# A change to a kernel

A Trainium2 kernel in raw Bass. Each change is traced through the code before it is run; then its result is given, and at the end why.

## The inputs

The reference program's inputs, by name, type and shape:

~~~text
x: float32 [4096, 128]
adj: float32 [4096, 4096]
L0_gnn_W1: float32 [128, 128]
L0_gnn_b1: float32 [128]
L0_gnn_W2: float32 [128, 128]
L0_gnn_b2: float32 [128]
L1_gnn_ff0_w: float32 [2, 128, 128]
L1_gnn_ff1_w: float32 [2, 128, 128]
L1_gnn_attn_w: float32 [2, 256]
L1_gnn_g1: float32 [128]
L1_gnn_b1: float32 [128]
L1_gnn_g2: float32 [128]
L1_gnn_b2: float32 [128]
~~~

## The kernel

This version passes the check below. Parts that the changes do not touch are left out, as marked.

~~~python
from contextlib import ExitStack
import concourse.bass as bass
from concourse import mybir
F32 = mybir.dt.float32
BF16 = mybir.dt.bfloat16
U8 = mybir.dt.uint8
I32 = mybir.dt.int32
ALU = mybir.AluOpType
ACT = mybir.ActivationFunctionType
AX_X = mybir.AxisListType.X
P = 128
GW = 512
BPG = GW // P
WIDE = 1024
JB = 2
RING = 4
SLOPE = 0.01
WINDOW = 48.0
LN_EPS = 1e-5
TINY = 1e-30
class Count:
    def __init__(self, turn, step, start):
        self.turn, self.step, self.start = turn, step, start
    def __mul__(self, by):
        return Count(self.turn, self.step * by, self.start * by)
    def __add__(self, more):
        return Count(self.turn, self.step, self.start + more)
    def __sub__(self, less):
        return self + -less
def at_turn(count):
    if isinstance(count, Count):
        assert count.start >= 0, count.start
        return count.turn * count.step + count.start
    return count
def bcast(column, n):
    return column.unsqueeze(2).broadcast_to([column.shape[0], column.shape[1], n])
def build(nc, t, out):
    N, C = t["x"].shape
    K = t["ff0"].shape[0]
    B = N // P
    NG = N // GW
    NI = B // RING
    SN = 2
    G = N // WIDE
    GB = WIDE // P
    NC = B // JB
    TS = 4
    assert C == P and K == 2 and RING == BPG and NI > 3 and NG == 8 and G == 4 and NC == 16
    mask_dram = nc.dram_tensor("mask", [B, P, N], U8).ap()
    s_dram = nc.dram_tensor("s_src", [K, N], F32).ap()
    ctx = ExitStack()
    with ctx:
        block_scope = ctx
        def sb(name, shape, dtype, scope=None):
            return (scope or block_scope).enter_context(nc.sbuf_tensor(name, shape, dtype))
        def sem(name):
            return block_scope.enter_context(nc.semaphore(name))
        W = sb("W", [P, 4, B, C], F32)
        Z0, X1, Z1, ACC = range(4)
# ... lines 60 to 68 left out
        mixed = sb("mixed", [P, K, 2 * C + 1], F32)
# ... lines 70 to 73 left out
        y_bias = sb("y_bias", [P, K, C], F32)
        half = sb("half", [P, B], F32)
# ... lines 76 to 97 left out
        factor = sb("factor", [P, B], F32)
# ... lines 99 to 105 left out
        rs = sb("rs", [P, GB], F32)
        fin_bn = sb("fin_bn", [P, GB, 6], F32)
        fin_mv = sb("fin_mv", [P, GB, 2], F32)
        fin_scale = sb("fin_scale", [P, GB], F32)
        fin_shift = sb("fin_shift", [P, GB], F32)
# ... lines 111 to 135 left out
        T = sb("T", [P, TS, JB, WIDE], F32)
        mring = sb("mring", [P, TS, JB, WIDE], U8)
        Yw = sb("Yw", [P, B, C], F32)
        Rrow = sb("Rrow", [P, 2, WIDE], F32)
        A = sb("A", [P, B, 2 * C + 1], F32)
        numS = sb("numS", [P, WIDE], F32)
        mix = sb("mix", [P, GB, 2, C], F32)
        squares = sb("squares", [P, GB, C], F32)
        final = sb("final", [P, GB, C], F32)
        ps = ctx.enter_context(nc.psum_tensor("ps", [P, 8, GW], F32))
        def sems(names):
            return [sem(name) for name in names.split()]
        x_loaded = [sem(f"x_loaded{k}") for k in range(NG)]
# ... lines 149 to 170 left out
        row_in, row_capped, row_ready, relu_made, t_made, chunk_done = sems(
            "row_in row_capped row_ready relu_made t_made chunk_done")
        ref_step, drop_ready, factor_ready, kept = sems("ref_step drop_ready factor_ready kept")
        num_copied, fold_done, fold_read, inv_ready, att_made, squared, rs_step, rs_ready = sems(
            "num_copied fold_done fold_read inv_ready att_made squared rs_step rs_ready")
        y_scaled, y_ready, exp_y_ready, elu_low, elu_ready, sum_ready = sems(
            "y_scaled y_ready exp_y_ready elu_low elu_ready sum_ready")
        fin_stats, fin_moments, fin_step, fin_scaled, fin_shifted, out_ready, stored = sems(
            "fin_stats fin_moments fin_step fin_scaled fin_shifted out_ready stored")
        act_gate, dve_gate, pool_gate, sp_gate = sems("act_gate dve_gate pool_gate sp_gate")
        adj_rows = t["adj"].rearrange("(b p) n -> b p n", p=P)
        adj_cols = t["adjT"].rearrange("(b p) n -> b p n", p=P)
        out_v = out.rearrange("(b p) c -> p b c", p=P)
        def block_of(tensor, b):
            return tensor[:, bass.ds(b, 1), :].rearrange("p o n -> p (o n)")
        def row_of(tensor, g):
            return tensor[:, bass.ds(g * GW, GW)]
        def bank(g):
            return ps[:, bass.ds(g, 1), :].rearrange("p o n -> p (o n)")
        def dram_block(tensor, b):
            return tensor[bass.ds(b, 1), :, :].rearrange("o p n -> (o p) n")
        def group(k):
            return slice(k * BPG, (k + 1) * BPG)
        def cols(k, n=P):
            return slice(k * n, (k + 1) * n)
        FIRST = [(w1[:, :], t["W1"]), (b1bc[:, :], t["b1"].partition_broadcast(P)),
                 (b2bc[:, :], t["b2"].partition_broadcast(P))]
        CONSTS = [
# ... lines 199 to 205 left out
        ALL_CONSTS = 16 * len(CONSTS)
        ALL_FIRST = 16 * len(FIRST)
        ROW_CREDIT, COL_CREDIT = 2, RING
        STORE_CREDIT = 16
        MASK_CREDIT = B + COL_CREDIT
        AHEAD = LATE = 2
        ROUNDS = NI - 2
        FIRST_TURNS = [(u, B - RING + u) for u in range(RING)] + [(u, u) for u in range(AHEAD)]
        LAG = 2
        ROW_FROM = [max(0, b - LAG + 1) for b in range(B)]
        MAX_PASSES = 1 << 12
        STATS, MOMENTS, SHIFT = 1, 2, 3
        TURN = SHIFT + 1
        ZR = B // 2
        Z_EARLY = 8
        PHASE = NC
        def more_passes(eng):
            eng.wait_ge(npass_ready, 1)
            return eng.value_load(npass[0:1, 0:1], min_val=0, max_val=MAX_PASSES)
        def head_slice(tensor, h):
            return tensor[:, bass.ds(h, 1), :].rearrange("p o n -> p (o n)")
        def blocks_of(k, part=None):
            lo = k * GB + (0 if part is None else part * BPG)
            return slice(lo, lo + (GB if part is None else BPG))
        def half_of(part):
            return slice(part * BPG, (part + 1) * BPG)
        def mixed_half(part, which):
            return mix[:, half_of(part), bass.ds(which, 1), :].rearrange("p b o c -> p b (o c)")
        def plane(which, blocks):
            return W[:, bass.ds(which, 1), blocks, :].rearrange("p o b c -> p (o b) c")
        block = ctx.enter_context(nc.Block())
        @block.sync
        def _(sp):
            sp.wait_ge(x_loaded[NG // 2], 16)
            for b in range(B):
                u, lo = b % RING, ROW_FROM[b] * P
                sp.wait_ge(rowsum_done, b + 1)
                sp.dma_start(rowbuf[:, u % 2, lo:], adj_rows[b, :, lo:]).then_inc(row_loaded[u % 2], 16)
                sp.wait_ge(pe_block, b + 1)
                if b >= RING:
                    sp.wait_ge(colacc_done, b - RING + 1)
                sp.dma_start(colbuf[:, u, :], adj_cols[b, :, :]).then_inc(col_loaded[u], 16)
            sp.wait_ge(colacc_done, B - LAG)
            for u in range(AHEAD):
                sp.wait_ge(rowsum_done, B + ROW_CREDIT)
                sp.dma_start(rowbuf[:, u, :], dram_block(adj_cols, u)).then_inc(row_loaded[u], 16)
            def reload(u, b, turn):
                sp.wait_ge(pe_block, turn + (1 + MASK_CREDIT))
                sp.wait_ge(mask_made, turn + (1 + MASK_CREDIT))
                sp.dma_start(colbuf[:, u, :], dram_block(adj_cols, b)).then_inc(col_loaded[u], 16)
            for u in range(RING):
                reload(u, AHEAD + u, u)
# ... lines 258 to 262 left out
            def source_row(h, g):
                sp.dma_start(Rrow[:, g % 2, :], s_dram[bass.ds(h, 1), cols(g, WIDE)].rearrange("o n -> (o n)").partition_broadcast(P))\
                    .then_inc(row_in, 16)
            def store(f, k):
                sp.wait_ge(out_ready, at_turn(f + 1))
                sp.dma_start(out_v[:, blocks_of(k), :], final[:, :, :]).then_inc(stored, 16)
            def phase(q, g, next_h, f):
                for c in range(NC):
                    sp.wait_ge(t_made, at_turn(q * (G * NC) + (g * NC + c + 1)))
                    sp.dma_start(mring[:, c % TS, :, :],
                                 mask_dram[cols(c, JB), :, cols(g, WIDE)].rearrange("b p n -> p b n"))\
                        .then_inc(mask_loaded[c % TS], 16)
                    if c == 6:
                        if not (isinstance(q, int) and g == 0):
                            sp.wait_ge(relu_made, at_turn(q * (G * NC) + g * NC))
                        source_row(next_h, (g + 1) % G)
                    if c == NC - 1 and f is not None:
                        store(f, (g - 2) % G)
            sp.wait_ge(agg_done, 2 * NG)
            for s in range(SN):
                sp.wait_ge(mask_stored[s], 16 * (B // SN) + STORE_CREDIT)
            sp.sem_inc(stored, 16)
            sp.wait_ge(s_stored, 16)
            source_row(0, 0)
            n = None
            for g in range(G):
                if g == G - 1:
                    more = more_passes(sp)
                phase(0, g, 0 if g < G - 1 else (more == 0), None)
            with sp.Fori(0, more * 2 + 1) as turn:
                q = Count(turn, 1, 1)
                for g in range(G):
                    phase(q, g, (turn >= more) if g < G - 1 else (turn + 1 >= more), q * G + (g - G))
            last_phase = Count(more, 2 * G, 2 * G - 1)
            store(last_phase - 3, G - 2)
            store(last_phase - 2, G - 1)
            sp.wait_ge(stored, at_turn(last_phase * 16))
            sp.sem_inc(sp_gate, 1)
        @block.gpsimd
        def _(pool):
            pool.memset(ident[:, :], 0.0).then_inc(ident_ready, 1)
            pool.memset(half[:, :], -0.5).then_inc(ident_ready, 1)
            pool.wait_ge(ident_ready, 2)
            pool.affine_select(out=ident[:, :], in_=ident[:, :], compare_op=ALU.not_equal, fill=1.0, base=0,
                               pattern=[[-1, P]], channel_multiplier=1).then_inc(ident_ready, 1)
            pool.wait_ge(ident_ready, 3)
            pool.tensor_copy(ident_u8[:, :], ident[:, :]).then_inc(ident_ready, 1)
            pool.memset(keeps[:, 0:1], 1.0).then_inc(consts_ready, 1)
            pool.memset(keeps[:, 1:2], 0.0).then_inc(consts_ready, 1)
            pool.memset(mixed[:, :, 2 * C:2 * C + 1], 1.0 / C).then_inc(consts_ready, 1)
            pool.wait_ge(first_loaded, ALL_FIRST)
            for k in range(NG):
# ... lines 315 to 329 left out
            def pstep(instruction):
                done[0] += 1
                instruction.then_inc(pool_step, 1)
                pool.wait_ge(pool_step, done[0])
            for k in range(NG):
                pool.wait_ge(moments_ready, k + 1)
                pstep(pool.tensor_scalar(rstd[:, group(k)], mv[:, group(k), 1], LN_EPS, 1.0, ALU.add, ALU.mult))
                pool.tensor_tensor(rstd[:, group(k)], rstd[:, group(k)], half[:, group(k)], ALU.pow).then_inc(scale_ready, 1)
                pool.wait_ge(scale_ready, k + 1)
                r = r2[:, group(k)]
                pstep(pool.tensor_tensor(r, rstd[:, group(k)], rstd[:, group(k)], ALU.mult))
                pstep(pool.tensor_tensor(r, r, mv[:, group(k), 1], ALU.mult))
                pstep(pool.tensor_scalar(r, r, LN_EPS, 1.0, ALU.add, ALU.mult))
                pool.tensor_tensor(r, r, half[:, group(k)], ALU.pow).then_inc(r2_ready, 1)
            pool.wait_ge(span_ready, 1)
            pool.partition_all_reduce(top[:, :], span[:, :], P, bass.bass_isa.ReduceOp.max).then_inc(top_ready, 1)
            def row_scale(m, part):
                u = m * 2 + part
                pool.wait_ge(squared, at_turn(u + 1))
                pool.sem_inc(pool_gate, 1)
                pool.tensor_scalar(rs[:, half_of(part)], sumsq[:, half_of(part)], 1.0 / C, LN_EPS, ALU.mult, ALU.add)\
                    .then_inc(rs_step, 1)
                pool.wait_ge(rs_step, at_turn(u + 1))
                pool.tensor_tensor(rs[:, half_of(part)], rs[:, half_of(part)], half[:, 0:BPG], ALU.pow).then_inc(rs_ready, 1)
            def final_scale(f):
                pool.wait_ge(fin_moments, at_turn(f + 1))
                pool.sem_inc(pool_gate, 1)
                pool.tensor_scalar(fin_scale[:, :], fin_mv[:, :, 1], LN_EPS, 1.0, ALU.add, ALU.mult).then_inc(fin_step, 1)
                pool.wait_ge(fin_step, at_turn(f + 1))
                pool.tensor_tensor(fin_scale[:, :], fin_scale[:, :], half[:, 0:GB], ALU.pow).then_inc(fin_scaled, 1)
            for g in range(1, G):
                for part in range(2):
# ... lines 362 to 364 left out
                q = Count(turn, 1, 1)
                for g in range(G):
                    final_scale(q * G + (g - G))
                    for part in range(2):
                        row_scale(q * G + (g - 1), part)
            last_phase = Count(more, 2 * G, 2 * G - 1)
            final_scale(last_phase - 3)
            for part in range(2):
                row_scale(last_phase, part)
            final_scale(last_phase - 2)
        @block.scalar
        def _(act):
            for dst, src in FIRST:
                act.dma_start(dst, src).then_inc(first_loaded, 16)
            for k in range(NG):
                act.dma_start(x1[:, group(k), :], t["x"].rearrange("(b p) c -> p b c", p=P)[:, group(k), :])\
                    .then_inc(x_loaded[k], 16)
            for s in range(SN):
                act.sem_inc(mask_stored[s], STORE_CREDIT)
            for i in range(NG + 1):
                k = i
                if k < NG:
                    act.wait_ge(xT_done, k + 1)
                    act.activation(xT0[:, cols(k, GW)], ps[:, k, :], ACT.Copy).then_inc(xT_ready, 1)
                k = i - 1
                if k >= 0:
# ... lines 391 to 395 left out
            for b in range(B):
                act.wait_ge(row_loaded[b % 2], 16 * (b // 2 + 1))
                row = rowbuf[:, b % 2, ROW_FROM[b] * P:]
                act.activation(row, row, ACT.Copy, accum_out=rowpart[:, b % 2:b % 2 + 1]).then_inc(rowsum_done, 1)
                act.wait_ge(deg_ready, b + 1)
                act.activation(small[:, 3:4], small[:, 1:2], ACT.Sqrt).then_inc(root_ready, 1)
# ... lines 402 to 407 left out
            for head in range(K):
                at = (1 - head) * C
                act.activation(mixed[:, head, at:at + C], ps[:, 0, cols(head)], ACT.Copy).then_inc(weights_read, 1)
            act.activation(wa[:, :], ps[:, 0, K * C:K * (C + 2)], ACT.Copy).then_inc(weights_read, 1)
            act.wait_ge(g_ready, NG)
            def supply(turn, u, b, tile):
                act.wait_ge(pe_block, turn + (MASK_CREDIT - 1))
                act.activation(stat[:, u, :], block_of(xw_g, b), ACT.Copy).then_inc(g_copied, 1)
                act.wait_ge(mask_made, turn + (1 + MASK_CREDIT))
                act.dma_start(dram_block(mask_dram, b), mtile[:, tile, :]).then_inc(mask_stored[tile], 16)
# ... lines 418 to 441 left out
            def read_z(r):
                act.wait_ge(z_done, r + 1)
                act.activation(W[:, Z0:Z1 + 1:2, 2 * r:2 * r + 2, :],
                               ps[:, 4 + r % 4, :].rearrange("p (b h c) -> p h b c", b=2, h=K), ACT.Copy).then_inc(z_read, 1)
# ... lines 446 to 451 left out
            def turn_weights(q):
                if not isinstance(q, int):
                    act.wait_ge(relu_made, at_turn(q * (G * NC)))
                act.wait_ge(below_ready, at_turn(q + 1))
                act.activation(ratio[:, :], below[:, :], ACT.Exp, scale=1.0 - SLOPE)
                act.activation(weight[:, :], below[:, :], ACT.Exp, scale=SLOPE).then_inc(exp_ready, 1)
                act.wait_ge(exp_ready, at_turn(q + 1))
            def exp_row(ph, slot):
                act.wait_ge(row_capped, at_turn(ph + 1))
                act.activation(Rrow[:, slot, :], Rrow[:, slot, :], ACT.Exp, scale=1.0 - SLOPE).then_inc(row_ready, 1)
            def relus(q, g, c):
                at = q * (G * NC) + (g * NC + c)
                act.wait_ge(chunk_done, at_turn(at + 1))
                if c == 0:
                    act.wait_ge(row_ready, at_turn(q * G + (g + 1)))
                for j in range(JB):
                    last = act.activation(T[:, c % TS, j, :], Rrow[:, g % 2, :], ACT.Relu,
                                          scale=ratio[:, c * JB + j:c * JB + j + 1], bias=small[:, 8:9])
                last.then_inc(relu_made, 1)
            def exp_factor(q, g):
                act.wait_ge(drop_ready, at_turn(q * G + (g - G + 1)))
                act.activation(factor[:, blocks_of(g)], drop[:, :], ACT.Exp).then_inc(factor_ready, 1)
            def copy_sums(m, k):
                act.wait_ge(chunk_done, at_turn(m * NC + (NC + TS)))
                if not (isinstance(m, int) and m == 0):
                    act.wait_ge(fold_done, at_turn(m * 2))
                lo = (k % 2) * 2
                act.activation(numS[:, :], ps[:, lo:lo + 2, :].rearrange("p a n -> p (a n)"), ACT.Copy).then_inc(num_copied, 1)
            def square(m, h, part):
                u = m * 2 + part
                act.wait_ge(att_made, at_turn(u + 1))
                act.sem_inc(act_gate, 1)
                for i in range(part * BPG, (part + 1) * BPG):
                    last = act.activation(squares[:, i, :], mix[:, i, bass.ds(1 - h, 1), :].rearrange("p o c -> p (o c)"),
                                          ACT.Square, accum_out=sumsq[:, i:i + 1])
                last.then_inc(squared, 1)
            def scale_y(m, h, part):
                u = m * 2 + part
                act.wait_ge(rs_ready, at_turn(u + 1))
                act.sem_inc(act_gate, 1)
                for i in range(part * BPG, (part + 1) * BPG):
                    last = act.activation(mix[:, i, bass.ds(1 - h, 1), :].rearrange("p o c -> p (o c)"),
                                          mix[:, i, bass.ds(h, 1), :].rearrange("p o c -> p (o c)"),
                                          ACT.Copy, scale=rs[:, i:i + 1])
                last.then_inc(y_scaled, 1)
            def exp_y(m, h, part):
                u = m * 2 + part
                act.wait_ge(y_ready, at_turn(u + 1))
                act.sem_inc(act_gate, 1)
                act.activation(mixed_half(part, h), mixed_half(part, 1 - h), ACT.Exp, scale=float(K)).then_inc(exp_y_ready, 1)
            def final_rows(f, k, dst, part):
                if part == 0:
                    act.wait_ge(fin_shifted, at_turn(f + 1))
                    act.wait_ge(stored, at_turn(f * 16 + 16))
                    act.sem_inc(act_gate, 1)
                for i in range(part * BPG, (part + 1) * BPG):
                    last = act.activation(final[:, i, :], W[:, bass.ds(dst, 1), k * GB + i, :].rearrange("p o c -> p (o c)"),
                                          ACT.Identity, scale=fin_scale[:, i:i + 1], bias=fin_shift[:, i:i + 1])
                if part == 1:
                    last.then_inc(out_ready, 1)
            def ending(s, m, h, k, finish):
                if s == 4:
                    copy_sums(m, k)
                if s in (11, 15):
                    square(m, h, (s - 11) // 4)
                if s in (12, 16):
                    scale_y(m, h, (s - 12) // 4)
                if s in (14, 18):
                    exp_y(m, h, (s - 14) // 4)
                if s in (25, 26) and finish:
                    final_rows(m - 2, k, ACC - 3 * h, s - 25)
# ... lines 523 to 540 left out
                        relus(q, g, c)
                        if c == 8:
                            exp_factor(q, g)
                        if c == 13:
                            exp_row(q * G + (g + 1), (g + 1) % 2)
                        for back in (2, 1):
                            h = (turn >= more) if g >= back else (turn > more)
                            ending(c + PHASE * (back - 1), q * G + (g - back), h, (g - back) % G, True)
            last_phase = Count(more, 2 * G, 2 * G - 1)
            for s in range(2 * PHASE):
                if s < PHASE:
                    ending(s + PHASE, last_phase - 1, 1, G - 2, True)
                ending(s, last_phase, 1, G - 1, True)
        @block.vector
        def _(v):
            v.sem_inc(rowsum_done, ROW_CREDIT)
            v.sem_inc(mask_made, MASK_CREDIT)
            v.sem_inc(t_made, TS)
            v.memset(zeros[:, :], 0.0).then_inc(zeros_ready, 1)
            v.memset(small[:, 8:9], -1.0).then_inc(zeros_ready, 1)
            v.wait_ge(ident_ready, 4)
            DS = 7
            def add_columns(b):
                lo, u = (b + LAG) * P, b % RING
                if b == 0:
                    v.wait_ge(xw_done, NG)
                    v.tensor_copy(colacc[:, lo:], colbuf[:, u, lo:]).then_inc(colacc_done, 1)
                else:
                    v.wait_ge(colacc_done, b)
                    v.tensor_tensor(colacc[:, lo:], colacc[:, lo:], colbuf[:, u, lo:], ALU.add).then_inc(colacc_done, 1)
# ... lines 571 to 638 left out
            def add_self(block, b):
                own = block[:, bass.ds(b * P, P)]
                v.tensor_tensor(own, own, ident[:, :], ALU.add).then_inc(own_ready, 1)
            def make_mask(turn, block, b, tile, stored):
                v.wait_ge(mask_stored[tile], stored)
                v.tensor_scalar(mtile[:, tile, :], block, 0.0, None, ALU.is_gt).then_inc(tile_step, 1)
                v.wait_ge(tile_step, turn + 1)
                own = mtile[:, tile, bass.ds(b * P, P)]
                v.tensor_tensor(own, own, ident_u8[:, :], ALU.max).then_inc(mask_made, 1)
# ... lines 648 to 665 left out
            def stats(k):
                v.wait_ge(rows_ready, k + 1)
                for b in range(k * BPG, (k + 1) * BPG):
                    last = v.bn_stats(bn[:, b, :], x1[:, b, :])
                last.then_inc(stats_ready, 1)
            def moments(k):
                v.wait_ge(stats_ready, k + 1)
                for b in range(k * BPG, (k + 1) * BPG):
                    last = v.bn_aggr(mv[:, b, :], bn[:, b, :])
                last.then_inc(moments_ready, 1)
# ... lines 676 to 708 left out
            def set_window(q, h):
                v.tensor_scalar(gref[:, LO:LO + 1], gref[:, CUR:CUR + 1], -WINDOW, None, ALU.add).then_inc(gref_step, 1)
                v.tensor_scalar(below[:, :], head_slice(st, 2 + h), gref[:, CUR:CUR + 1], 0.0, ALU.subtract, ALU.min)\
                    .then_inc(below_ready, 1)
            def set_inside(q, h, stage):
                if stage == 0:
                    v.tensor_scalar(inside[:, :], head_slice(st, 2 + h), gref[:, CUR:CUR + 1], None, ALU.is_le)\
                        .then_inc(inside_step, 1)
                else:
                    v.wait_ge(inside_step, at_turn(q * 2 + 1))
                    v.wait_ge(gref_step, at_turn(q * 2 + 2))
                    v.scalar_tensor_tensor(out=inside[:, :], in0=head_slice(st, 2 + h), scalar=gref[:, LO:LO + 1],
                                           in1=inside[:, :], op0=ALU.is_gt, op1=ALU.mult).then_inc(inside_step, 1)
            def cap_row(ph, slot):
                v.wait_ge(row_in, at_turn(ph * 16 + 16))
                v.tensor_scalar(Rrow[:, slot, :], Rrow[:, slot, :], gref[:, CUR:CUR + 1], WINDOW, ALU.add, ALU.min)\
                    .then_inc(row_capped, 1)
            def weigh_weights(q):
                v.wait_ge(exp_ready, at_turn(q + 1))
                v.wait_ge(inside_step, at_turn(q * 2 + 2))
                v.tensor_tensor(weight[:, :], weight[:, :], inside[:, :], ALU.mult).then_inc(weigh_step, 1)
                v.wait_ge(weigh_step, at_turn(q * 2 + 1))
                v.tensor_tensor(r2w[:, :], weight[:, :], r2[:, :], ALU.mult).then_inc(weigh_step, 1)
                v.wait_ge(weigh_step, at_turn(q * 2 + 2))
            def weigh(q, c):
                if not isinstance(q, int):
                    v.wait_ge(chunk_done, at_turn(q * (G * NC) + (c + 1 + TS - NC)))
                for b in range(c * JB, (c + 1) * JB):
                    last = v.tensor_scalar(Yw[:, b, :], x1[:, b, :], r2w[:, b:b + 1], weight[:, b:b + 1],
                                           ALU.mult, ALU.add)
                last.then_inc(yw_ready, 1)
            def mask(q, g, c):
                at = q * (G * NC) + (g * NC + c)
                v.wait_ge(mask_loaded[c % TS], at_turn(q * (G * NC // TS * 16) + (g * (NC // TS) + c // TS + 1) * 16))
                v.wait_ge(relu_made, at_turn(at + 1))
                tile = T[:, c % TS, :, :].rearrange("p b n -> p (b n)")
                v.scalar_tensor_tensor(out=tile, in0=tile, scalar=1.0,
                                       in1=mring[:, c % TS, :, :].rearrange("p b n -> p (b n)"),
                                       op0=ALU.add, op1=ALU.mult).then_inc(t_made, 1)
            def cap_sources(h, g):
                s_src = st[:, bass.ds(h, 1), blocks_of(g)].rearrange("p o b -> p (o b)")
                v.tensor_scalar(capped[:, :], s_src, gref[:, CUR:CUR + 1], WINDOW, ALU.add, ALU.min).then_inc(ref_step, 1)
            def log_scale(h, g):
                s_src = st[:, bass.ds(h, 1), blocks_of(g)].rearrange("p o b -> p (o b)")
                v.scalar_tensor_tensor(out=log_part[:, :], in0=capped[:, :], scalar=SLOPE - 1.0, in1=s_src,
                                       op0=ALU.mult, op1=ALU.add).then_inc(ref_step, 1)
            def first_reference(g, s):
                if s == 0:
                    cap_sources(0, g)
                if s == 1:
                    v.wait_ge(ref_step, at_turn(g * 2 + 1))
                    log_scale(0, g)
                if s == 2:
                    v.wait_ge(ref_step, at_turn(g * 2 + 2))
                    v.tensor_scalar(ref[:, blocks_of(g)], log_part[:, :], gref[:, CUR:CUR + 1], None, ALU.add)
# ... lines 764 to 780 left out
                    v.wait_ge(ref_step, at_turn(at + 4))
                    v.tensor_tensor(drop[:, :], drop[:, :], has_sum[:, :], ALU.mult).then_inc(drop_ready, 1)
                if s == 4:
                    v.wait_ge(drop_ready, at_turn(q * G + (g - G + 1)))
                    v.scalar_tensor_tensor(out=own, in0=log_part[:, :], scalar=gref[:, CUR:CUR + 1], in1=drop[:, :],
                                           op0=ALU.add, op1=ALU.subtract)
                if s == 5:
                    kept_sums = A[:, blocks_of(g), :].rearrange("p b c -> p (b c)")
                    v.tensor_scalar(kept_sums, kept_sums, keeps[:, bass.ds(new_head, 1)], None, ALU.mult).then_inc(kept, 1)
            def take_sums(m, k, part, first_pass):
                u = m * 2 + part
                v.wait_ge(fold_done, at_turn(u + 1))
                blocks = blocks_of(k, part)
                if first_pass:
                    v.tensor_copy(A[:, blocks, :], ps[:, 4:4 + BPG, 0:2 * C + 1]).then_inc(fold_read, 1)
                else:
                    if part == 0:
                        v.wait_ge(factor_ready, at_turn(m - (G - 2)))
                        v.wait_ge(kept, at_turn(m - (G - 2)))
                    for i, b in enumerate(range(k * GB + part * BPG, k * GB + (part + 1) * BPG)):
                        last = v.scalar_tensor_tensor(out=A[:, b, :], in0=ps[:, 4 + i, 0:2 * C + 1], scalar=factor[:, b:b + 1],
                                                      in1=A[:, b, :], op0=ALU.mult, op1=ALU.add)
                    last.then_inc(fold_read, 1)
            def mix_rows(m, h, k, part):
                u = m * 2 + part
                v.wait_ge(fold_read, at_turn(u + 1))
                v.reciprocal(inv[:, half_of(part)], A[:, blocks_of(k, part), 2 * C]).then_inc(inv_ready, 1)
                v.wait_ge(inv_ready, at_turn(u + 1))
                v.sem_inc(dve_gate, 1)
                for i in range(part * BPG, (part + 1) * BPG):
                    b = k * GB + i
                    last = v.scalar_tensor_tensor(out=mix[:, i, :, :], in0=A[:, b, 0:2 * C].rearrange("p (o c) -> p o c", o=2),
                                                  scalar=inv[:, i:i + 1], in1=W[:, bass.ds(h, 2), b, :],
                                                  op0=ALU.mult, op1=ALU.add)
                last.then_inc(att_made, 1)
            def add_bias(m, h, part):
                u = m * 2 + part
                v.wait_ge(y_scaled, at_turn(u + 1))
                v.sem_inc(dve_gate, 1)
                y = mixed_half(part, 1 - h)
                v.tensor_tensor(y, y, head_slice(y_bias, h).unsqueeze(1).broadcast_to([P, BPG, C]), ALU.add).then_inc(y_ready, 1)
            def elu(m, h, k, part, stage):
                u = m * 2 + part
                e = mixed_half(part, h)
                if stage == 0:
                    v.wait_ge(exp_y_ready, at_turn(u + 1))
                    v.sem_inc(dve_gate, 1)
                    v.tensor_scalar(e, e, 1.0, 1.0 / K, ALU.min, ALU.mult).then_inc(elu_low, 1)
                elif stage == 1:
                    v.wait_ge(elu_low, at_turn(u + 1))
                    v.sem_inc(dve_gate, 1)
                    v.scalar_tensor_tensor(out=e, in0=e, scalar=-1.0 / K, in1=mixed_half(part, 1 - h),
                                           op0=ALU.add, op1=ALU.max).then_inc(elu_ready, 1)
                else:
                    v.wait_ge(elu_ready, at_turn(u + 1))
                    v.sem_inc(dve_gate, 1)
                    blocks = blocks_of(k, part)
                    v.tensor_tensor(plane(ACC - 3 * h, blocks), plane(X1 + 2 * h, blocks), e, ALU.add).then_inc(sum_ready, 1)
            def final_stats(m, h, k, part):
                f = m - 2
                v.wait_ge(sum_ready, at_turn(m * 2 + part + 1))
                v.sem_inc(dve_gate, 1)
                for i in range(part * BPG, (part + 1) * BPG):
                    last = v.bn_stats(fin_bn[:, i, :], W[:, bass.ds(ACC - 3 * h, 1), k * GB + i, :].rearrange("p o c -> p (o c)"))
                last.then_inc(fin_stats, 1)
            def final_moments(f):
                v.wait_ge(fin_stats, at_turn(f * 2 + 2))
                v.sem_inc(dve_gate, 1)
                for i in range(GB):
                    last = v.bn_aggr(fin_mv[:, i, :], fin_bn[:, i, :])
                last.then_inc(fin_moments, 1)
            def final_shift(f):
                v.wait_ge(fin_scaled, at_turn(f + 1))
                v.scalar_tensor_tensor(out=fin_shift[:, :], in0=fin_mv[:, :, 0], scalar=-1.0, in1=fin_scale[:, :],
                                       op0=ALU.mult, op1=ALU.mult).then_inc(fin_shifted, 1)
            def ending(s, m, h, k, first_pass, finish):
                if s in (7, 11):
                    take_sums(m, k, (s - 7) // 4, first_pass)
                if s in (8, 12):
                    mix_rows(m, h, k, (s - 8) // 4)
                if s in (13, 17):
                    add_bias(m, h, (s - 13) // 4)
                for stage in range(3):
                    if s in (15 + stage, 19 + stage):
                        elu(m, h, k, (s - 15 - stage) // 4, stage)
                if finish:
                    if s in (20, 22):
                        final_stats(m, h, k, (s - 20) // 2)
                    if s == 23:
                        final_moments(m - 2)
                    if s == 24:
                        final_shift(m - 2)
# ... lines 873 to 882 left out
            for g in range(G):
                if g == G - 1:
                    more = more_passes(v)
                for c in range(NC):
# ... lines 887 to 903 left out
                    if g == 2 and c == 5:
                        v.memset(A[:, blocks_of(G - 1), :], 0.0).then_inc(kept, 1)
                        v.memset(factor[:, blocks_of(G - 1)], 1.0).then_inc(factor_ready, 1)
                    for back in (2, 1):
                        if g >= back:
                            ending(c + PHASE * (back - 1), g - back, 0, g - back, True, False)
                    if g == G - 1:
                        if c == 9:
                            v.tensor_copy(gref[:, CUR:CUR + 1], gref[:, bass.ds(more == 0, 1)]).then_inc(gref_step, 1)
                        if c == 10:
                            v.wait_ge(gref_step, 3)
# ... lines 915 to 921 left out
            with v.Fori(0, more * 2 + 1) as turn:
# ... lines 923 to 925 left out
                for g in range(G):
                    for c in range(NC):
# ... lines 928 to 934 left out
                        if g == G - 1:
                            if c == 9:
                                v.tensor_copy(gref[:, CUR:CUR + 1], gref[:, bass.ds(turn + 1 == more, 1)]).then_inc(gref_step, 1)
                            if c == 10:
                                v.wait_ge(gref_step, at_turn(q * 2 + 3))
                                set_window(q + 1, turn + 1 >= more)
                            if c in (10, 11):
                                set_inside(q + 1, turn + 1 >= more, c - 10)
                            if c == 12:
                                cap_row(q * G + G, 0)
                        elif c == 12:
                            cap_row(q * G + (g + 1), (g + 1) % 2)
            last_phase = Count(more, 2 * G, 2 * G - 1)
            for s in range(2 * PHASE):
                if s < PHASE:
                    ending(s + PHASE, last_phase - 1, 1, G - 2, False, True)
                ending(s, last_phase, 1, G - 1, False, True)
        @block.tensor
        def _(pe):
            def multiply(*args, **kw):
                return pe.matmul(*args, skip_group_check=True, **kw)
            def zero_banks(start, stop, k):
                return multiply(ps[:, k, :], zeros[:, 0:P], zeros[:, :], start=start, stop=stop)
            def aggregate(u, blocks):
                for k in range(NG):
                    last = multiply(ps[:, k, :], stat[:, u, :], blocks[:, u, cols(k, GW)], start=False, stop=False)
                return last
            def add_bias(own, u):
                return multiply(own, b1bc[:, :], diag[:, u, :], start=False, stop=False)
            def times_w2(k):
                pe.wait_ge(hT_ready, k + 1)
                for ib in range(BPG):
                    last = multiply(ps[:, k, cols(ib)], hT[:, k % SN, cols(ib)], w2[:, :], start=True, stop=True)
                last.then_inc(hw_done, 1)
# ... lines 969 to 989 left out
            with pe.Fori(0, NI - 1) as i:
                for u in range(RING):
                    pe.wait_ge(col_loaded[u], i * 16 + 16)
                    pe.wait_ge(stat_ready, i * RING + (u + 1))
                    aggregate(u, colbuf)
                    add_bias(ps[:, bass.ds(i, 1), cols(u)].rearrange("p o n -> p (o n)"), u).then_inc(pe_block, 1)
            for u in range(RING):
                pe.wait_ge(col_loaded[u], NI * 16)
# ... lines 998 to 1074 left out
            def multiply_z(r):
                if r >= 4:
                    pe.wait_ge(z_read, r - 3)
                for i in range(2):
                    last = multiply(ps[:, 4 + r % 4, cols(i, 2 * C)], x1T[:, cols(2 * r + i)],
                                    gff[:, :, :].rearrange("p k c -> p (k c)"), start=True, stop=True)
                last.then_inc(z_done, 1)
# ... lines 1082 to 1086 left out
            last.then_inc(mix_done, 1)
            def chunk(q, g, c):
                pe.wait_ge(t_made, at_turn(q * (G * NC) + (g * NC + c + TS + 1)))
                if g == 0:
                    pe.wait_ge(yw_ready, at_turn(q * NC + (c + 1)))
                if c == 0:
                    if not isinstance(q, int) or g >= 2:
                        pe.wait_ge(num_copied, at_turn(q * G + (g - 1)))
                    elif g == 1:
                        pe.wait_ge(mix_ready, K)
                for j in range(JB):
                    for part in range(2):
                        last = multiply(ps[:, (g % 2) * 2 + part, :], Yw[:, c * JB + j, :], T[:, c % TS, j, cols(part, GW)],
                                        start=c == 0 and j == 0, stop=c == NC - 1 and j == JB - 1)
                last.then_inc(chunk_done, 1)
            def fold_sums(m, h, part):
                u = m * 2 + part
                if part == 0:
                    pe.wait_ge(num_copied, at_turn(m + 1))
                if not (isinstance(u, int) and u == 0):
                    pe.wait_ge(fold_read, at_turn(u))
                else:
                    pe.wait_ge(z_read, ZR)
                for ib in range(BPG):
                    last = multiply(ps[:, 4 + ib, 0:2 * C + 1], numS[:, cols(part * BPG + ib)],
                                    mixed[:, bass.ds(h, 1), :].rearrange("p o c -> p (o c)"), start=True, stop=True)
                last.then_inc(fold_done, 1)
            def ending(s, m, h):
                if s in (2, 6):
                    fold_sums(m, h, (s - 2) // 4)
# ... lines 1117 to 1119 left out
                    if g == 0 and c < ZR - Z_EARLY:
                        multiply_z(Z_EARLY + c)
                    if g >= 1:
                        ending(c, g - 1, 0)
            more = more_passes(pe)
            with pe.Fori(0, more * 2 + 1) as turn:
                q = Count(turn, 1, 1)
                for g in range(G):
                    for c in range(NC):
                        chunk(q, g, c)
                        ending(c, q * G + (g - 1), (turn >= more) if g >= 1 else (turn > more))
            last_phase = Count(more, 2 * G, 2 * G - 1)
            for s in range(PHASE):
                ending(s, last_phase, 1)
_INS = ["x", "adj", "adjT", "W1", "b1", "W2", "b2", "ff0", "ff0T", "ff1T", "attnT",
        "ln1_g", "ln1_b", "ln2_g", "ln2_b"]
def kernel(x, adj, L0_gnn_W1, L0_gnn_b1, L0_gnn_W2, L0_gnn_b2, L1_gnn_ff0_w, L1_gnn_ff1_w, L1_gnn_attn_w,
           L1_gnn_g1, L1_gnn_b1, L1_gnn_g2, L1_gnn_b2):
    import numpy as np
    from concourse import bacc
    from concourse.bass_utils import run_bass_kernel_spmd
    ff0, ff1, attn = np.asarray(L1_gnn_ff0_w), np.asarray(L1_gnn_ff1_w), np.asarray(L1_gnn_attn_w)
    heads, c = ff0.shape[0], ff0.shape[1]
    given = {
        "x": x, "adj": adj, "adjT": np.asarray(adj).T,
        "W1": L0_gnn_W1, "b1": L0_gnn_b1, "W2": L0_gnn_W2, "b2": L0_gnn_b2,
        "ff0": ff0, "ff0T": ff0.transpose(0, 2, 1), "ff1T": ff1.transpose(0, 2, 1),
        "attnT": attn.reshape(heads, 2, c).transpose(2, 0, 1),
        "ln1_g": L1_gnn_g1, "ln1_b": L1_gnn_b1, "ln2_g": L1_gnn_g2, "ln2_b": L1_gnn_b2,
    }
    arrays = {name: np.ascontiguousarray(given[name]) for name in _INS}
    nc = bacc.Bacc("TRN2", target_bir_lowering=False, num_devices=1)
    t = {name: nc.dram_tensor(f"in_{name}", arrays[name].shape, F32, kind="ExternalInput").ap() for name in _INS}
    out = nc.dram_tensor("out", arrays["x"].shape, F32, kind="ExternalOutput").ap()
    build(nc, t, out)
    r = run_bass_kernel_spmd(nc, [{f"in_{name}": a for name, a in arrays.items()}], core_ids=[0])
    return r.results[0]["out"]
~~~

## The check

Each version is built for the chip and then run in the instruction-level simulator with its race detector on. The run must end, and the outputs must be finite and agree with the reference within bounds. A version can fail by a data race, a semaphore race, a deadlock, NaN or inf, wrong values, a read of memory that it has not written, or a refusal by the build. The simulator fills memory that was never written with NaN and refuses most reads of bytes that still belong to an earlier tile.

## Change 1, to the kernel above

~~~diff
--- before.py
+++ after.py
@@ -178,6 +178,8 @@
         fin_stats, fin_moments, fin_step, fin_scaled, fin_shifted, out_ready, stored = sems(
             "fin_stats fin_moments fin_step fin_scaled fin_shifted out_ready stored")
         act_gate, dve_gate, pool_gate, sp_gate = sems("act_gate dve_gate pool_gate sp_gate")
+        half_done, tail_copied, tail_stats, tail_moments, tail_step, tail_scaled, tail_shifted, tail_ready = sems(
+            "half_done tail_copied tail_stats tail_moments tail_step tail_scaled tail_shifted tail_ready")
         adj_rows = t["adj"].rearrange("(b p) n -> b p n", p=P)
         adj_cols = t["adjT"].rearrange("(b p) n -> b p n", p=P)
         out_v = out.rearrange("(b p) c -> p b c", p=P)
@@ -231,6 +233,9 @@
             return slice(part * BPG, (part + 1) * BPG)
         def mixed_half(part, which):
             return mix[:, half_of(part), bass.ds(which, 1), :].rearrange("p b o c -> p b (o c)")
+        tail_rows = numS[:, :].rearrange("p (b c) -> p b c", c=C)
+        TAIL_BANK = [4, 0]
+        SPLIT = NC - TS
         def plane(which, blocks):
             return W[:, bass.ds(which, 1), blocks, :].rearrange("p o b c -> p (o b) c")
         block = ctx.enter_context(nc.Block())
@@ -295,8 +300,10 @@
                     phase(q, g, (turn >= more) if g < G - 1 else (turn + 1 >= more), q * G + (g - G))
             last_phase = Count(more, 2 * G, 2 * G - 1)
             store(last_phase - 3, G - 2)
-            store(last_phase - 2, G - 1)
-            sp.wait_ge(stored, at_turn(last_phase * 16))
+            for part in range(2):
+                sp.wait_ge(tail_ready, part + 1)
+                sp.dma_start(out_v[:, blocks_of(G - 1, part), :], tail_rows[:, half_of(part), :]).then_inc(stored, 16)
+            sp.wait_ge(stored, at_turn((last_phase + 1) * 16))
             sp.sem_inc(sp_gate, 1)
         @block.gpsimd
         def _(pool):
@@ -371,7 +378,15 @@
             final_scale(last_phase - 3)
             for part in range(2):
                 row_scale(last_phase, part)
-            final_scale(last_phase - 2)
+            for part in range(2):
+                own = fin_scale[:, half_of(part)]
+                pool.wait_ge(tail_moments, part + 1)
+                if part == 0:
+                    pool.wait_ge(out_ready, at_turn(last_phase - 2))
+                    pool.sem_inc(pool_gate, 1)
+                pool.tensor_scalar(own, fin_mv[:, half_of(part), 1], LN_EPS, 1.0, ALU.add, ALU.mult).then_inc(tail_step, 1)
+                pool.wait_ge(tail_step, part + 1)
+                pool.tensor_tensor(own, own, half[:, 0:BPG], ALU.pow).then_inc(tail_scaled, 1)
         @block.scalar
         def _(act):
             for dst, src in FIRST:
@@ -547,10 +562,31 @@
                             h = (turn >= more) if g >= back else (turn > more)
                             ending(c + PHASE * (back - 1), q * G + (g - back), h, (g - back) % G, True)
             last_phase = Count(more, 2 * G, 2 * G - 1)
-            for s in range(2 * PHASE):
-                if s < PHASE:
-                    ending(s + PHASE, last_phase - 1, 1, G - 2, True)
-                ending(s, last_phase, 1, G - 1, True)
+            previous = last_phase - 1
+            def copy_half(part):
+                if part == 0:
+                    act.wait_ge(half_done, at_turn(Count(more, 2, 1)))
+                    act.wait_ge(fold_done, at_turn(last_phase * 2))
+                    act.sem_inc(act_gate, 1)
+                else:
+                    act.wait_ge(chunk_done, at_turn(last_phase * NC + (NC + TS)))
+                act.activation(numS[:, cols(part, GW)], ps[:, 2 + part, :], ACT.Copy).then_inc(tail_copied, 1)
+            scale_y(previous, 1, 1)
+            exp_y(previous, 1, 1)
+            copy_half(0)
+            for part in range(2):
+                final_rows(previous - 2, G - 2, ACC - 3, part)
+            copy_half(1)
+            for part in range(2):
+                square(last_phase, 1, part)
+            for part in range(2):
+                exp_y(last_phase, 1, part)
+            for part in range(2):
+                act.wait_ge(tail_shifted, part + 1)
+                for i in range(part * BPG, (part + 1) * BPG):
+                    last = act.activation(tail_rows[:, i, :], W[:, Z0, (G - 1) * GB + i, :],
+                                          ACT.Identity, scale=fin_scale[:, i:i + 1], bias=fin_shift[:, i:i + 1])
+                last.then_inc(tail_ready, 1)
         @block.vector
         def _(v):
             v.sem_inc(rowsum_done, ROW_CREDIT)
@@ -787,7 +823,7 @@
                 if s == 5:
                     kept_sums = A[:, blocks_of(g), :].rearrange("p b c -> p (b c)")
                     v.tensor_scalar(kept_sums, kept_sums, keeps[:, bass.ds(new_head, 1)], None, ALU.mult).then_inc(kept, 1)
-            def take_sums(m, k, part, first_pass):
+            def take_sums(m, k, part, first_pass, bank=4):
                 u = m * 2 + part
                 v.wait_ge(fold_done, at_turn(u + 1))
                 blocks = blocks_of(k, part)
@@ -798,7 +834,7 @@
                         v.wait_ge(factor_ready, at_turn(m - (G - 2)))
                         v.wait_ge(kept, at_turn(m - (G - 2)))
                     for i, b in enumerate(range(k * GB + part * BPG, k * GB + (part + 1) * BPG)):
-                        last = v.scalar_tensor_tensor(out=A[:, b, :], in0=ps[:, 4 + i, 0:2 * C + 1], scalar=factor[:, b:b + 1],
+                        last = v.scalar_tensor_tensor(out=A[:, b, :], in0=ps[:, bank + i, 0:2 * C + 1], scalar=factor[:, b:b + 1],
                                                       in1=A[:, b, :], op0=ALU.mult, op1=ALU.add)
                     last.then_inc(fold_read, 1)
             def mix_rows(m, h, k, part):
@@ -945,10 +981,49 @@
                         elif c == 12:
                             cap_row(q * G + (g + 1), (g + 1) % 2)
             last_phase = Count(more, 2 * G, 2 * G - 1)
-            for s in range(2 * PHASE):
-                if s < PHASE:
-                    ending(s + PHASE, last_phase - 1, 1, G - 2, False, True)
-                ending(s, last_phase, 1, G - 1, False, True)
+            previous = last_phase - 1
+            def tail_y(part):
+                u = last_phase * 2 + part
+                v.wait_ge(rs_ready, at_turn(u + 1))
+                v.sem_inc(dve_gate, 1)
+                for i in range(part * BPG, (part + 1) * BPG):
+                    last = v.scalar_tensor_tensor(out=mix[:, i, 0, :], in0=mix[:, i, 1, :], scalar=rs[:, i:i + 1],
+                                                  in1=y_bias[:, 1, :], op0=ALU.mult, op1=ALU.add)
+                last.then_inc(y_ready, 1)
+            def tail_norm(part):
+                v.wait_ge(sum_ready, at_turn(last_phase * 2 + part + 1))
+                v.sem_inc(dve_gate, 1)
+                for i in range(part * BPG, (part + 1) * BPG):
+                    last = v.bn_stats(fin_bn[:, i, :], W[:, Z0, (G - 1) * GB + i, :])
+                last.then_inc(tail_stats, 1)
+                v.wait_ge(tail_stats, part + 1)
+                for i in range(part * BPG, (part + 1) * BPG):
+                    last = v.bn_aggr(fin_mv[:, i, :], fin_bn[:, i, :])
+                last.then_inc(tail_moments, 1)
+            def tail_shift(part):
+                v.wait_ge(tail_scaled, part + 1)
+                v.scalar_tensor_tensor(out=fin_shift[:, half_of(part)], in0=fin_mv[:, half_of(part), 0], scalar=-1.0,
+                                       in1=fin_scale[:, half_of(part)], op0=ALU.mult, op1=ALU.mult).then_inc(tail_shifted, 1)
+            elu(previous, 1, G - 2, 0, 1)
+            add_bias(previous, 1, 1)
+            elu(previous, 1, G - 2, 0, 2)
+            for stage in range(3):
+                elu(previous, 1, G - 2, 1, stage)
+            for part in range(2):
+                final_stats(previous, 1, G - 2, part)
+            final_moments(previous - 2)
+            take_sums(last_phase, G - 1, 0, False)
+            final_shift(previous - 2)
+            mix_rows(last_phase, 1, G - 1, 0)
+            take_sums(last_phase, G - 1, 1, False, TAIL_BANK[1])
+            mix_rows(last_phase, 1, G - 1, 1)
+            for part in range(2):
+                tail_y(part)
+                for stage in range(3):
+                    elu(last_phase, 1, G - 1, part, stage)
+                tail_norm(part)
+            for part in range(2):
+                tail_shift(part)
         @block.tensor
         def _(pe):
             def multiply(*args, **kw):
@@ -1099,6 +1174,16 @@
                         last = multiply(ps[:, (g % 2) * 2 + part, :], Yw[:, c * JB + j, :], T[:, c % TS, j, cols(part, GW)],
                                         start=c == 0 and j == 0, stop=c == NC - 1 and j == JB - 1)
                 last.then_inc(chunk_done, 1)
+            def chunk_half(q, g, c, part):
+                if part == 0:
+                    pe.wait_ge(t_made, at_turn(q * (G * NC) + (g * NC + c + TS + 1)))
+                for j in range(JB):
+                    last = multiply(ps[:, (g % 2) * 2 + part, :], Yw[:, c * JB + j, :], T[:, c % TS, j, cols(part, GW)],
+                                    start=False, stop=c == NC - 1 and j == JB - 1)
+                if part == 1:
+                    last.then_inc(chunk_done, 1)
+                elif c == NC - 1:
+                    last.then_inc(half_done, 1)
             def fold_sums(m, h, part):
                 u = m * 2 + part
                 if part == 0:
@@ -1126,11 +1211,22 @@
                 q = Count(turn, 1, 1)
                 for g in range(G):
                     for c in range(NC):
-                        chunk(q, g, c)
+                        if g == G - 1 and c >= SPLIT:
+                            chunk_half(q, g, c, 0)
+                        else:
+                            chunk(q, g, c)
                         ending(c, q * G + (g - 1), (turn >= more) if g >= 1 else (turn > more))
+                for c in range(SPLIT, NC):
+                    chunk_half(q, G - 1, c, 1)
             last_phase = Count(more, 2 * G, 2 * G - 1)
-            for s in range(PHASE):
-                ending(s, last_phase, 1)
+            for part in range(2):
+                pe.wait_ge(tail_copied, part + 1)
+                if part == 0:
+                    pe.wait_ge(fold_read, at_turn(last_phase * 2))
+                for ib in range(BPG):
+                    last = multiply(ps[:, TAIL_BANK[part] + ib, 0:2 * C + 1], numS[:, cols(part * BPG + ib)],
+                                    mixed[:, 1, :], start=True, stop=True)
+                last.then_inc(fold_done, 1)
 _INS = ["x", "adj", "adjT", "W1", "b1", "W2", "b2", "ff0", "ff0T", "ff1T", "attnT",
         "ln1_g", "ln1_b", "ln2_g", "ln2_b"]
 def kernel(x, adj, L0_gnn_W1, L0_gnn_b1, L0_gnn_W2, L0_gnn_b2, L1_gnn_ff0_w, L1_gnn_ff1_w, L1_gnn_attn_w,
~~~

### Trace

1. Hunks in order.
- Eight new semaphores.
- `tail_rows`, a view of `numS`; `TAIL_BANK = [4, 0]`; `SPLIT = 12`.
- SP: the last store becomes two half stores from `tail_rows`; the final `stored` target rises by 16.
- Pool: the last `final_scale` becomes two halves of `fin_scale`.
- ACT: the epilogue loop becomes an explicit list; `copy_half` reads banks 2 and 3; tail rows are written into `numS`.
- DVE: `take_sums` gains `bank`; the epilogue is listed explicitly, with `tail_y`, `tail_norm`, `tail_shift`.
- PE: `chunk_half` for c 12..15 of g = 3 in every turn; the last fold goes to banks 4..7, then 0..3.

2. PE split. At g = 3, `(g % 2) * 2 + part` gives bank 2 for part 0 and bank 3 for part 1. Chunk 0 is still a full `chunk`, with `start` on both banks, so `start=False` at c = 12 accumulates. Each bank still gets 16 chunks of two matmuls, and `stop` falls on its c = 15, j = 1. `half_done` rises once per turn. With more = 0 there is one turn, and `Count(more, 2, 1)` asks for 1; with more = 2 there are five turns, and it asks for 5.

3. Can withholding `chunk_done` for 12..15 stall the ring? The copy target `m * NC + (NC + TS)` shows a credit of TS. `relus` at chunk 12 waits `at + 1`, which means chunk 8 is complete; chunk 15 needs chunk 11. Both are full chunks. PE part 0 waits only for `t_made`, and part 1 waits for nothing. Next turn's chunk 0 ReLU needs chunk 12 part 1, already ahead of it in PE's stream. `T` and `Yw` stay protected: part 1 increments `chunk_done` only after all part 0 reads, and the Trainium skill's TensorE page states that matmuls complete in program order. `weigh(q, 12)` targets chunk 12's count exactly. Where `weigh` is called is partly left out (lines 928 to 934); `turn_weights` waits for every ReLU of the previous turn, and no printed line puts the call ahead of mask 15.

4. Which endings remain after the loop? With back = 1 at g = 3, `previous` has run s = 0..15. DVE still owes it s 16 (elu 0 stage 1), 17 (elu 0 stage 2, bias 1), 19..21, stats 20 and 22, moments 23, shift 24. All are in the list. ACT owes s 16, 18, 25, 26: `scale_y`, `exp_y`, two `final_rows`. All present. Pool did `row_scale` for `previous` in the loop and keeps `final_scale(last_phase - 3)`, which is `previous - 2`.

5. Is there a cycle among the lists?
- ACT `scale_y(previous, 1, 1)` feeds DVE `add_bias`, whose `y_ready` feeds `exp_y`; DVE's preceding `elu` stage 1 needs only `elu_low` from the loop.
- `copy_half(0)` precedes `final_rows`, so PE's fold 0 and DVE's `take_sums(last, 0)` can run; `final_shift` follows, then `final_rows` opens, then `copy_half(1)`.
- DVE `mix_rows(last, 0)` and `take_sums(last, 1)` need no later ACT work. Both `square` calls need both `mix_rows`, which precede `tail_y(0)`.
- Pool row scales both halves before waiting for `tail_moments`. ACT's `exp_y(last, 1, 1)` needs `tail_y(1)`, which needs `exp_y` of part 0, already issued.
No cycle.

6. PSUM. Does `copy_half(0)` collide with part 1? It reads bank 2 after `half_done`, while PE writes bank 3. Fold part 0 writes banks 4..7 after `fold_read >= last_phase * 2`, so both halves of `previous` have been read. Part 1 writes banks 0..3 after `tail_copied >= 2`, so banks 2 and 3 are copied; banks 0 and 1 belonged to `previous`, and PE waited for its `num_copied` in `fold_sums`. DVE reads 4..7 while PE may write 0..3: disjoint banks. An output of 257 fp32 is 1028 bytes, inside a bank.

7. `numS`. `copy_half(0)` waits `fold_done` at `last_phase * 2`, so all earlier folds have read it. Later ACT overwrites it with `tail_rows`. Has PE finished reading? Both tail folds increment `fold_done`; DVE waits for both in `take_sums`, long before `tail_shifted`. That chain closes the overwrite. `num_copied` loses its last increment, but the only waiter for that value was the removed `fold_sums(last)`.

8. `mix` arithmetic. For h = 1, `scale_y` wrote index 0 from index 1 times `rs`, and `add_bias` added `y_bias` head 1. `tail_y` fuses precisely those: `in0=mix[:, i, 1, :]`, `in1=y_bias[:, 1, :]`, out index 0. ACT's square reads index 0; its completion reaches DVE through `squared`, Pool and `rs_ready`, so the write is ordered on a new engine. `y_ready` still rises once per half, so `exp_y` finds `u + 1`. `mix_rows(last)` overwrites both halves after `final_stats` waited for `sum_ready` of both, and `exp_y_ready` covers ACT's reads.

9. Normalisation buffers. `fin_bn` reuse follows `final_shift`'s wait on `fin_scaled`, which follows `fin_moments`. `fin_mv` was read by Pool before `fin_scaled`; DVE's own read in `final_shift` is ordered through `fin_shifted`, ACT's `final_rows`, `squared`, Pool and `rs_ready`. May Pool overwrite `fin_scale` while ACT reads it? Pool waits `out_ready >= last_phase - 2`; f = last - 3 gives count f + 1 = last - 2, the end of that `final_rows`. `fin_shift` is rewritten only after `tail_scaled`, so the same wait covers it. `tail_norm` reads plane Z0, and `ACC - 3` is 0; it waits `sum_ready`, and `tail_stats` separates stats from aggregation.

10. Stores. `stored` starts at 16; f = 0..last-3 adds (last - 2) * 16, giving (last - 1) * 16. Two halves bring it to (last + 1) * 16, the new target. Several stores can now be in flight on one semaphore. The DMA page of the Trainium skill warns that partial counts may come from different transfers. Does any wait use a partial count here? ACT's last `stored` wait precedes `store(last_phase - 3)`, and SP waits only for the full sum. Each half waits for `tail_ready`, set by the last of its four activations.

11. Operands: Pool touches SBUF only, DVE reads one PSUM tensor, `half[:, 0:BPG]` matches the four-column halves. SBUF does not grow. The total number of semaphores cannot be formed from the printed lines.

12. Weighing. No count, order or operand fails. The riskiest access is fold part 1 into banks 0..3, closed by `pe.wait_ge(tail_copied, part + 1)` together with the in-loop `num_copied` wait; next is the `numS` reuse, closed by the `fold_done` chain. The left-out `weigh` call site is the remaining doubt. The forecast is a pass.

Verdict before the run: it passes the check (chance of passing: 87 in 100).

### Result

The version passed the check. It also gave the right result on a Trainium2 chip.

## Why change 1 passed

A near version deadlocked:

~~~text
DeadlockException: Deadlock detected!
simulate(): machine quiescent with 21 timeline(s) still parked — deadlock:
  Core 0: DVE waits for an instruction of its own.
  The program has branches, so an instruction said to be still to come may never run.
  Core 0: DVE is stuck at I-6154 (EventSemaphore, just before kernel.py:874): elu_ready (Sem208) is 12 and must be >= 13. DVE I-6161 (TensorScalarPtr, kernel.py:868) would add 1, but comes 5 instructions after this wait, on the same engine; 2 more instructions would add to it.
[cut]
~~~

From that version to this one:

~~~diff
--- before.py
+++ after.py
@@ -1005,4 +1005,5 @@
                 v.scalar_tensor_tensor(out=fin_shift[:, half_of(part)], in0=fin_mv[:, half_of(part), 0], scalar=-1.0,
                                        in1=fin_scale[:, half_of(part)], op0=ALU.mult, op1=ALU.mult).then_inc(tail_shifted, 1)
+            elu(previous, 1, G - 2, 0, 1)
             add_bias(previous, 1, 1)
             elu(previous, 1, G - 2, 0, 2)
~~~

The DVE epilogue is now a hand-written list, so every stage the loop leaves unfinished must be named once. After the last turn `ending` has run `previous` only through s = 15, which is `elu` stage 0 of part 0. Stage 1 of that half belongs to s = 16. `elu(previous, 1, G - 2, 0, 1)` supplies it and its `elu_ready` increment.

The near version lacks only that line. If `more` is 0, `last_phase` is 7 and `previous` is 6, so u = 12. Stage 2 then waits for `elu_ready` at 13, while phases 0 to 5, two halves each, have given 12. These are the message's values. DVE I-6154 is therefore the wait in `elu(previous, 1, G - 2, 0, 2)`. I-6161, which would add 1, is likely stage 1 of `previous` part 1, later in the same stream; the two further adders fit the two halves of `last_phase`. DVE waits for its own later instruction, so nothing can release it.

The rule comes from the code and the message: an in-order engine cannot pass a wait whose missing increment it issues later. In the earlier kernel the generated `ending(s + PHASE, ...)` sequence ran s = 16 and kept the stage.

The trace in hindsight. The forecast was right. Step 4 decided it: it listed what DVE still owed from s = 16, "elu 0 stage 1" first, and found it in the list; step 5 placed it before `add_bias`, which the list puts ahead of stage 2. Recounted: `elu_ready` target 13 for u = 12 with `more` 0; `half_done` 1 and 5 for one and five turns; `stored` target (last + 1) * 16; 257 fp32 are 1028 bytes. Step 12 ranked the banks 0..3 fold as riskiest, while the near version broke at the stage list of step 4. Step 3's `weigh` call site rested on left-out lines and step 11 could not total the semaphores; the passing build settles the second for this version, and the passing run the first only for the turns that the check's inputs run.

To carry over. When a software-pipelined epilogue loop is replaced by an explicit list, write down the last stage each half reached in the loop, and check that each later stage appears once, before the same engine's wait on its count.
